# Normalisation phase re-tiled into half-size units: 256 rows per unit, eight slots, four PSUM tiles decoupled from the unit size

A Trainium2 kernel in raw Bass, reviewed for correctness before it was run.

## The reference

~~~python
import numpy as np
import jax
import jax.numpy as jnp
def _softmax(x, axis=-1):
    return jax.nn.softmax(x, axis=axis)
def _gelu(x):
    return jax.nn.gelu(x, approximate=True)
def _silu(x):
    return jax.nn.silu(x)
def _sigmoid(x):
    return jax.nn.sigmoid(x)
def _layernorm(x, axis=-1, eps=1e-5):
    m = jnp.mean(x, axis=axis, keepdims=True)
    v = jnp.var(x, axis=axis, keepdims=True)
    return (x - m) / jnp.sqrt(v + eps)
def _scatter_add(tgt, idx, src, axis=0):
    return tgt.at[idx].add(src)
def _segment_sum(src, seg, n):
    return jax.ops.segment_sum(src, seg, n)
kernel_name = 'mk_adj_resnorm_d1_adj_1024_13214b'
def setup_inputs(seed: int = 0):
    np.random.seed(seed)
    _w = jnp.asarray
    def _rec_inputs():
        import jax
        import jax.numpy as jnp
        _gk = jax.random.key(seed)
        x = -0.000125 + 0.9999 * jax.random.normal(jax.random.fold_in(_gk, 1), (16, 1024, 1024), jnp.float32)
        _a = jax.random.bernoulli(jax.random.fold_in(_gk, 2), 0.03125, (16, 1024, 1024))
        _a = jnp.logical_or(_a, jnp.swapaxes(_a, -1, -2))
        _a = jnp.logical_or(_a, jnp.eye(1024, dtype=bool))
        _af = _a.astype(jnp.float32)
        _af = _af * jax.random.uniform(jax.random.fold_in(_gk, 3), (16, 1024, 1024), jnp.float32, 0.05, 0.999994)
        adj = _af
        return x, adj
    x, adj = _rec_inputs()
    def _L0_gnn_setup():
        import jax, jax.numpy as jnp
        import numpy as np
        B, N, H, E = (64, 512, 1024, 4)
        BN_EPS = 1e-05
        key = jax.random.key(seed)
        ks = jax.random.split(key, 6)
        x = jax.random.normal(ks[0], (B, N, H), dtype=jnp.float32)
        adj = jax.random.uniform(ks[1], (B, N, N), dtype=jnp.float32)
        stdv = 1.0 / np.sqrt(H)
        expert_w = jax.random.uniform(ks[2], (E, H, H), minval=-stdv, maxval=stdv, dtype=jnp.float32)
        r_std = 1.0 / np.sqrt(H)
        router_w = jax.random.uniform(ks[3], (H, E), minval=-r_std, maxval=r_std, dtype=jnp.float32)
        router_b = jax.random.uniform(ks[4], (E,), minval=-r_std, maxval=r_std, dtype=jnp.float32)
        bn_gamma = jnp.ones((E, H), dtype=jnp.float32)
        bn_beta = jnp.zeros((E, H), dtype=jnp.float32)
        return {'x': x, 'adj': adj, 'router_w': router_w, 'router_b': router_b, 'expert_w': expert_w, 'bn_gamma': bn_gamma, 'bn_beta': bn_beta}
    _L0_gnn_all = _L0_gnn_setup()
    _L0_gnn_in = {k: v for k, v in _L0_gnn_all.items() if k in ('router_w', 'router_b', 'expert_w', 'bn_gamma', 'bn_beta', )}
    del _L0_gnn_all
    return {
        "x": x,
        "adj": adj,
        "L0_gnn_router_w": _L0_gnn_in["router_w"],
        "L0_gnn_router_b": _L0_gnn_in["router_b"],
        "L0_gnn_expert_w": _L0_gnn_in["expert_w"],
        "L0_gnn_bn_gamma": _L0_gnn_in["bn_gamma"],
        "L0_gnn_bn_beta": _L0_gnn_in["bn_beta"],
    }
def reference(x, adj, L0_gnn_router_w, L0_gnn_router_b, L0_gnn_expert_w, L0_gnn_bn_gamma, L0_gnn_bn_beta):
    import jax
    import jax.numpy as jnp
    def _L0_gnn_ref(x, adj, router_w, router_b, expert_w, bn_gamma, bn_beta):
        import jax, jax.numpy as jnp
        import numpy as np
        B, N, H, E = (64, 512, 1024, 4)
        BN_EPS = 1e-05
        scores = x.mean(axis=1) @ router_w + router_b
        top1 = jnp.argmax(scores, axis=-1)
        n_exp = expert_w.shape[0]
        W = expert_w[top1]
        support = jnp.einsum('bnh,bhk->bnk', x, W)
        out = jnp.einsum('bnm,bmk->bnk', adj, support)
        s = jax.ops.segment_sum(out.sum(axis=1), top1, num_segments=n_exp)
        ss = jax.ops.segment_sum((out * out).sum(axis=1), top1, num_segments=n_exp)
        cnt = jax.ops.segment_sum(jnp.ones_like(top1, dtype=out.dtype), top1, num_segments=n_exp) * out.shape[1]
        cnt = jnp.maximum(cnt, 1.0)[:, None]
        mean = s / cnt
        var = ss / cnt - mean * mean
        m = mean[top1][:, None, :]
        inv = jax.lax.rsqrt(var[top1][:, None, :] + BN_EPS)
        y = (out - m) * inv * bn_gamma[top1][:, None, :] + bn_beta[top1][:, None, :]
        return jax.nn.relu(y)
    x = _layernorm(x + _L0_gnn_ref(x, adj, L0_gnn_router_w, L0_gnn_router_b, L0_gnn_expert_w, L0_gnn_bn_gamma, L0_gnn_bn_beta), axis=-1)
    return x
_drawn_inputs = setup_inputs
def setup_inputs(seed=0):
    import zlib
    import numpy as np
    out = dict(_drawn_inputs(seed))
    spreads = {'L0_gnn_bn_gamma': (1.0, 0.2), 'L0_gnn_bn_beta': (0.0, 0.1)}
    factors = {}
    for name, (base, spread) in spreads.items():
        noise = np.random.default_rng([zlib.crc32(name.encode()), seed]).standard_normal(out[name].shape)
        drawn = base * np.exp(spread * noise) if base else spread * noise
        out[name] = jnp.asarray(drawn.astype(out[name].dtype))
    for name, factor in factors.items():
        out[name] = (out[name] * factor).astype(out[name].dtype)
    return out
~~~

## The kernel before

This version passed the check below.

~~~python
from contextlib import ExitStack
import concourse.bass as bass
from concourse import mybir
F32 = mybir.dt.float32
F32R = mybir.dt.float32r
U32 = mybir.dt.uint32
ALU = mybir.AluOpType
ACT = mybir.ActivationFunctionType
AX_X = mybir.AxisListType.X
P = 128
BANK = 512
BN_EPS = 1e-5
LN_EPS = 1e-5
def graph_layer(nc, x, adj, router_w, router_b, expert_w, bn_gamma, bn_beta, y):
    B, N, H = x.shape
    E = router_w.shape[1]
    K = expert_w.shape[2]
    C = H // P
    assert N == H == K and C == 8 and E == 4 and N == 2 * BANK
    STEPS = 2 * C
    PAIR = 2 * P
    PAIRS = C // 2
    PAIR_IN = 16 * 4
    QUAD = 4
    SCORES = 8
    GB = 2 * E * C
    QUADRANT = 32
    QUADS = P // QUADRANT
    adj_blocks = adj.rearrange("b (c i r) (j m) -> b c j r i m", i=QUADS, r=QUADRANT, j=QUADS)
    x_pairs = x.rearrange("b (j c r) (q h) -> b q j r c h", j=QUADS, r=QUADRANT, h=PAIR)
    w_pairs = expert_w.rearrange("e (c j r) (q k) -> e q j r c k", j=QUADS, r=QUADRANT, k=PAIR)
    outT = nc.dram_tensor("outT_scratch", (B, K, N), F32, kind="Internal").ap()
    outT_rows = outT.rearrange("b (c p) n -> b c p n", p=P)
    with ExitStack() as whole:
        def sem(name):
            return whole.enter_context(nc.semaphore(name))
        stats = whole.enter_context(nc.sbuf_tensor("stats", [P, B, C, 4, 3], F32))
        choice = whole.enter_context(nc.sbuf_tensor("choice", [1, B], F32))
        ones = whole.enter_context(nc.sbuf_tensor("ones", [P, P], F32))
        ident = whole.enter_context(nc.sbuf_tensor("ident", [P, P], F32))
        gb_rows = whole.enter_context(nc.sbuf_tensor("gb_rows", [GB, P], F32))
        carried = sem("carried")
        gb_in = sem("gb_in")
        ROWS = BANK
        TILES = ROWS // P
        UNITS = B * N // ROWS
        PER_GRAPH = N // ROWS
        SLOTS = 4
        EARLY = 2
        outT_units = outT.rearrange("b (c p) (u n) -> b u p c n", p=P, n=ROWS)
        x_units = x.rearrange("b (u t p) h -> (b u) p t h", t=TILES, p=P)
        y_units = y.rearrange("b (u t p) h -> (b u) p t h", t=TILES, p=P)
        at = nc.sbuf_base
        KEPT = C * N * 4
        UNIT = C * ROWS * 4
        whole.enter_context(nc.sbuf_tensor("adjT_or_units", [P, 2 * C * N], F32))
        adjT_hi = nc.alloc_sbuf_tensor_at("adjT_hi", [P, C, N], F32R, offset=at)
        adjT_lo = nc.alloc_sbuf_tensor_at("adjT_lo", [P, C, N], F32R, offset=at + KEPT)
        out_u = [nc.alloc_sbuf_tensor_at(f"out_u{i}", [P, C, ROWS], F32, offset=at + 2 * i * UNIT)
                 for i in range(EARLY)]
        x_u = [nc.alloc_sbuf_tensor_at(f"x_u{i}", [P, TILES, H], F32, offset=at + (2 * i + 1) * UNIT)
               for i in range(EARLY)]
        out_in = [sem(f"out_in{i}") for i in range(SLOTS)]
        x_in = [sem(f"x_in{i}") for i in range(SLOTS)]
        def load_unit(sp, graph, part, unit, slot):
            sp.dma_start(out_u[slot][:], outT_units[graph, part]).then_inc(out_in[slot], 16)
            sp.dma_start(x_u[slot][:], x_units[unit]).then_inc(x_in[slot], 16)
        with ExitStack() as ctx:
            def sb(name, shape, dt=F32):
                return ctx.enter_context(nc.sbuf_tensor(name, shape, dt))
            def psum(name, shape):
                return ctx.enter_context(nc.psum_tensor(name, shape, F32))
            zT_hi, zT_lo = sb("zT_hi", [P, C, N], F32R), sb("zT_lo", [P, C, N], F32R)
            raw = [sb(f"raw{i}", [P, C, PAIR]) for i in range(2)]
            st_hi = [sb(f"st_hi{i}", [P, C, P], F32R) for i in range(2)]
            st_lo = [sb(f"st_lo{i}", [P, C, P], F32R) for i in range(2)]
            adj_raw = [sb(f"adj_raw{i}", [P, QUADS, N // QUADS]) for i in range(QUAD)]
            turned = [sb(f"turned{i}", [P, C, P]) for i in range(2)]
            out_sb = [sb(f"out_sb{i}", [P, N]) for i in range(2)]
            x_sums = sb("x_sums", [P, H])
            x_mean = sb("x_mean", [P, C])
            r_w = sb("r_w", [P, C, SCORES])
            r_b = sb("r_b", [1, SCORES])
            scores = sb("scores", [1, SCORES])
            best = sb("best", [1, 8])
            best_at = sb("best_at", [1, 8], U32)
            acc = [psum(f"acc{i}", [P, N]) for i in range(2)]
            p_router = psum("p_router", [P, BANK])
            ones_ready = sem("ones_ready")
            ident_ready = sem("ident_ready")
            router_in = sem("router_in")
            raw_in = [sem(f"raw_in{i}") for i in range(2)]
            adj_in = [sem(f"adj_in{i}") for i in range(QUAD)]
            adj_first_in = [sem(f"adj_first_in{i}") for i in range(QUAD)]
            out_stored = [sem(f"out_stored{i}") for i in range(2)]
            st_hi_ready = sem("st_hi_ready")
            st_lo_ready = sem("st_lo_ready")
            products_done = sem("products_done")
            acc_free_act = sem("acc_free_act")
            acc_free_dve = sem("acc_free_dve")
            adj_turned = sem("adj_turned")
            adjT_hi_ready = sem("adjT_hi_ready")
            adjT_lo_ready = sem("adjT_lo_ready")
            out_copied = sem("out_copied")
            x_summed = sem("x_summed")
            x_totals = sem("x_totals")
            x_means = sem("x_means")
            scored = sem("scored")
            router_dve = sem("router_dve")
            chosen = sem("chosen")
            with nc.Block() as block:
                @block.sync
                def _(sp):
                    def load_quadrants(tile, src, landed):
                        for j in range(QUADS):
                            sp.dma_start(tile[j * QUADRANT:(j + 1) * QUADRANT], src[j]).then_inc(landed, 16)
                    for c in range(QUAD):
                        load_quadrants(adj_raw[c], adj_blocks[0, c], adj_first_in[c])
                        if c % 2:
                            load_quadrants(raw[c // 2], x_pairs[0, c // 2], raw_in[c // 2])
                    def load(pair, step, src):
                        sp.wait_ge(st_hi_ready, step - 2)
                        sp.wait_ge(st_lo_ready, step - 2)
                        load_quadrants(raw[pair % 2], src, raw_in[pair % 2])
                    def load_graph(b):
                        for q in range(2, PAIRS):
                            sp.wait_ge(x_summed, b * PAIRS + q - 1)
                            sp.sem_inc(carried, 1)
                            load(q, b * STEPS + 2 * q, x_pairs[b, q])
                        sp.wait_ge(chosen, b + 1)
                        sp.sem_inc(carried, 1)
                        e = sp.value_load(best_at[0:1, 0:1], min_val=0, max_val=E - 1)
                        for q in range(PAIRS):
                            load(q, b * STEPS + C + 2 * q, w_pairs[e, q])
                    with sp.Fori(0, B - 1) as b:
                        load_graph(b)
                        for q in range(2):
                            load(q, b * STEPS + STEPS + 2 * q, x_pairs[b + 1, q])
                    load_graph(B - 1)
                    sp.wait_ge(products_done, (B - 1) * STEPS + C)
                    for s in out_stored:
                        sp.wait_ge(s, 16 * (C // 2 + 1))
                    for slot in range(EARLY):
                        load_unit(sp, slot // PER_GRAPH, slot % PER_GRAPH, slot, slot)
                @block.gpsimd
                def _(pool):
                    pool.memset(ones[:], 1.0).then_inc(ones_ready, 1)
                    pool.memset(ident[:], 0.0).then_inc(ident_ready, 1)
                    pool.wait_ge(ident_ready, 1)
                    pool.affine_select(out=ident[:], in_=ident[:], compare_op=ALU.not_equal, fill=1.0, base=0,
                                       pattern=[[-1, P]], channel_multiplier=1).then_inc(ident_ready, 1)
                    def load_adj(block_no, slot, src):
                        pool.wait_ge(adj_turned, block_no - QUAD + 1)
                        for j in range(QUADS):
                            pool.dma_start(adj_raw[slot][j * QUADRANT:(j + 1) * QUADRANT],
                                           src[j]).then_inc(adj_in[slot], 16)
                    for c in range(QUAD, C):
                        load_adj(c, c - QUAD, adj_blocks[0, c])
                    with pool.Fori(1, B) as b:
                        for c in range(C):
                            load_adj(b * C + c, c % QUAD, adj_blocks[b, c])
                @block.tensor
                def _(pe):
                    pe.wait_ge(ones_ready, 1)
                    pe.wait_ge(ident_ready, 2)
                    def products(step, c, mv_hi, mv_lo, before_last=None):
                        pe.wait_ge(st_hi_ready, step + 1)
                        pe.wait_ge(st_lo_ready, step + 1)
                        pe.wait_ge(acc_free_act, step + 1)
                        pe.wait_ge(acc_free_dve, step + 1)
                        for t in range(C):
                            if t == C - 1 and before_last:
                                before_last()
                            for n, (st, mv) in enumerate(((st_hi, mv_hi), (st_hi, mv_lo), (st_lo, mv_hi))):
                                for half in range(N // BANK):
                                    cols = slice(half * BANK, (half + 1) * BANK)
                                    last = pe.matmul(acc[c % 2][:, cols], st[c % 2][:, t, :], mv[:, t, cols],
                                                     start=(t == 0 and n == 0), stop=(t == C - 1 and n == 2))
                        last.then_inc(products_done, 1)
                    with pe.Fori(0, B) as b:
                        pe.wait_ge(adjT_hi_ready, b * C + C)
                        pe.wait_ge(adjT_lo_ready, b * C + C)
                        for c in range(C):
                            if c == 5:
                                pe.wait_ge(x_summed, b * PAIRS + PAIRS)
                                for h in range(C):
                                    last = pe.matmul(p_router[:, h:h + 1], x_sums[:, h * P:(h + 1) * P],
                                                     ones[:, 0:1], start=True, stop=True)
                                last.then_inc(x_totals, 1)
                            if c == 6:
                                pe.wait_ge(x_means, b + 1)
                                for h in range(C):
                                    last = pe.matmul(p_router[0:1, 64:64 + SCORES], x_mean[:, h:h + 1], r_w[:, h, :],
                                                     start=(h == 0), stop=(h == C - 1))
                                last.then_inc(scored, 1)
                            products(b * STEPS + c, c, adjT_hi, adjT_lo)
                        with pe.Fori(0, C // QUAD) as quad:
                            for j in range(QUAD):
                                step = b * STEPS + C + quad * QUAD + j
                                def last_z():
                                    pe.wait_ge(acc_free_act, step + 2)
                                    pe.wait_ge(acc_free_dve, step + 2)
                                products(step, j, zT_hi, zT_lo, before_last=last_z)
                def block_of(c):
                    return slice(c * P, (c + 1) * P)
                @block.scalar
                def _(act):
                    act.dma_start(r_w[:, :, 0:E], router_w.rearrange("(c p) e -> p c e", p=P)).then_inc(router_in, 16)
                    act.dma_start(r_b[:, 0:E], router_b.rearrange("(a e) -> a e", a=1)).then_inc(router_in, 16)
                    for n, table in enumerate((bn_gamma, bn_beta)):
                        act.dma_start(gb_rows[n * E * C:(n + 1) * E * C, :],
                                      table.rearrange("e (c p) -> (e c) p", p=P)).then_inc(gb_in, 16)
                    act.sem_inc(acc_free_act, 2)
                    for s in out_stored:
                        act.sem_inc(s, 16)
                    def split_adj(block_no, slot, cols):
                        act.wait_ge(adj_turned, block_no + 1)
                        act.activation(adjT_hi[:, :, cols], turned[slot][:], ACT.Copy).then_inc(adjT_hi_ready, 1)
                    def split_stationary(slot, half, uses):
                        if half == 0:
                            act.wait_ge(raw_in[slot], PAIR_IN * uses)
                        act.activation(st_hi[half][:], raw[slot][:, :, half * P:(half + 1) * P],
                                       ACT.Copy).then_inc(st_hi_ready, 1)
                    for c in range(C):
                        split_adj(c, c % 2, block_of(c))
                        if c in (C - 4, C - 3):
                            split_stationary(0, c - C + 4, 1)
                    def z_chunks(b):
                        for c in range(C):
                            act.wait_ge(products_done, b * STEPS + c + 1)
                            act.activation(zT_hi[:, c, :], acc[c % 2][:], ACT.Copy).then_inc(acc_free_act, 1)
                            pair = c // 2 + 1
                            split_stationary(pair % 2, c % 2, b * PAIRS + pair // 2 + 1)
                    def out_chunk(b, quad, j, split_next=True, adj_next=True):
                        c = quad * QUAD + j
                        if adj_next:
                            split_adj(b * C + C + c, j % 2, bass.ds(c * P, P))
                        act.wait_ge(out_stored[j % 2], (b * (C // 2) + quad * (QUAD // 2) + j // 2 + 1) * 16)
                        act.wait_ge(products_done, b * STEPS + C + c + 1)
                        act.activation(out_sb[j % 2][:], acc[j % 2][:], ACT.Copy).then_inc(acc_free_act, 1)
                        if split_next:
                            pair = j // 2 + 1
                            split_stationary(pair % 2, j % 2, b * PAIRS + PAIRS // 2 + quad + pair // 2 + 1)
                        act.wait_ge(acc_free_act, b * STEPS + C + c + 3)
                        act.dma_start(outT_rows[b, c], out_sb[j % 2][:]).then_inc(out_stored[j % 2], 16)
                    with act.Fori(0, B - 1) as b:
                        z_chunks(b)
                        with act.Fori(0, C // QUAD) as quad:
                            for j in range(QUAD):
                                out_chunk(b, quad, j)
                    z_chunks(B - 1)
                    for c in range(C):
                        out_chunk(B - 1, c // QUAD, c % QUAD, split_next=c < C - 2, adj_next=False)
                    for s in out_stored:
                        act.wait_ge(s, 16 * (B * C // 2 + 1))
                @block.vector
                def _(dve):
                    dve.sem_inc(acc_free_dve, 2)
                    dve.wait_ge(router_in, 32)
                    for e in range(E, SCORES):
                        dve.tensor_copy(r_w[:, :, e:e + 1], r_w[:, :, E - 1:E])
                        dve.tensor_copy(r_b[:, e:e + 1], r_b[:, E - 1:E])
                    def turn_adj(slot, landed, uses, split_before=None):
                        if split_before is not None:
                            dve.wait_ge(adjT_lo_ready, split_before)
                        dve.wait_ge(landed[slot], PAIR_IN * uses)
                        dve.transpose(turned[slot % 2][:].rearrange("p c (i r) -> p c i r", r=QUADRANT),
                                      adj_raw[slot][:].rearrange("p i (c r) -> p c i r", r=QUADRANT)
                                      ).then_inc(adj_turned, 1)
                    def split_adj(block_no, slot, cols):
                        dve.wait_ge(adjT_hi_ready, block_no + 1)
                        dve.tensor_tensor(adjT_lo[:, :, cols], turned[slot][:], adjT_hi[:, :, cols].bitcast(F32),
                                          ALU.subtract).then_inc(adjT_lo_ready, 1)
                    def split_stationary(slot, half, step):
                        dve.wait_ge(st_hi_ready, step + 1)
                        dve.tensor_tensor(st_lo[half][:], raw[slot][:, :, half * P:(half + 1) * P],
                                          st_hi[half][:].bitcast(F32), ALU.subtract).then_inc(st_lo_ready, 1)
                    def sum_pair(pair, uses):
                        dve.wait_ge(raw_in[pair % 2], PAIR_IN * uses)
                        dve.tensor_reduce(x_sums[:, pair * PAIR:(pair + 1) * PAIR],
                                          raw[pair % 2][:].rearrange("p c h -> p h c"), AX_X,
                                          ALU.add).then_inc(x_summed, 1)
                    turn_adj(0, adj_first_in, 1)
                    for c in range(C):
                        if c + 1 < C:
                            turn_adj((c + 1) % QUAD, adj_first_in if c + 1 < QUAD else adj_in, 1, c if c else None)
                        split_adj(c, c % 2, block_of(c))
                        if c in (C - 3, C - 2):
                            split_stationary(0, c - C + 3, c - C + 3)
                    for pair in range(2):
                        sum_pair(pair, 1)
                    def z_chunks(b):
                        for c in range(C):
                            dve.wait_ge(acc_free_act, b * STEPS + c + 3)
                            dve.tensor_tensor(zT_lo[:, c, :], acc[c % 2][:], zT_hi[:, c, :].bitcast(F32),
                                              ALU.subtract).then_inc(acc_free_dve, 1)
                            split_stationary((c // 2 + 1) % 2, c % 2, b * STEPS + c + 2)
                            if c in (1, 3):
                                sum_pair(c // 2 + 2, b * PAIRS + 2)
                            if c == 4:
                                dve.wait_ge(x_totals, b + 1)
                                dve.tensor_scalar(x_mean[:], p_router[:, 0:C], 1.0 / N, None,
                                                  ALU.mult).then_inc(x_means, 1)
                            if c == 5:
                                dve.wait_ge(scored, b + 1)
                                dve.tensor_tensor(scores[:], p_router[0:1, 64:64 + SCORES], r_b[:],
                                                  ALU.add).then_inc(router_dve, 1)
                                dve.wait_ge(router_dve, 2 * b + 1)
                                dve.sem_inc(carried, 1)
                                dve.max(best[:], scores[:]).then_inc(router_dve, 1)
                                dve.wait_ge(router_dve, 2 * b + 2)
                                dve.sem_inc(carried, 1)
                                dve.max_index(best_at[:], best[:], scores[:]).then_inc(chosen, 1)
                                dve.wait_ge(chosen, b + 1)
                                dve.tensor_copy(choice[0:1, bass.ds(b, 1)], best_at[0:1, 0:1])
                    def out_chunk(b, quad, j, split_next=True, adj_next=True):
                        c = quad * QUAD + j
                        if adj_next:
                            turn_adj(j, adj_in, b * 2 + 1 + quad + 1, b * C + C + c - 1)
                            split_adj(b * C + C + c, j % 2, bass.ds(c * P, P))
                        dve.wait_ge(acc_free_act, b * STEPS + C + c + 3)
                        for half in range(N // BANK):
                            last = dve.bn_stats(
                                stats[:, b, c, 2 * half:2 * half + 2, :].rearrange("p g s -> p (g s)"),
                                acc[j % 2][:, half * BANK:(half + 1) * BANK])
                        last.then_inc(acc_free_dve, 1)
                        if split_next:
                            split_stationary((j // 2 + 1) % 2, j % 2, b * STEPS + C + c + 2)
                    with dve.Fori(0, B - 1) as b:
                        z_chunks(b)
                        with dve.Fori(0, C // QUAD) as quad:
                            for j in range(QUAD):
                                out_chunk(b, quad, j)
                        for pair in range(2):
                            sum_pair(pair, b * PAIRS + PAIRS + 1)
                    z_chunks(B - 1)
                    for c in range(C):
                        out_chunk(B - 1, c // QUAD, c % QUAD, split_next=c < C - 2, adj_next=False)
        STORES = 2
        STORED = 16 * STORES
        GROUP = N // 4
        with ExitStack() as ctx:
            def sb(name, shape, dt=F32):
                return ctx.enter_context(nc.sbuf_tensor(name, shape, dt))
            out_u += [sb(f"out_u{i}", [P, C, ROWS]) for i in range(EARLY, SLOTS)]
            x_u += [sb(f"x_u{i}", [P, TILES, H]) for i in range(EARLY, SLOTS)]
            tile_ps = [ctx.enter_context(nc.psum_tensor(f"tile_ps{i}", [P, K], F32)) for i in range(TILES)]
            choice_all = sb("choice_all", [P, B])
            is_expert = sb("is_expert", [P, E, B])
            per_count = sb("per_count", [P, E])
            squares = sb("squares", [P, B, C, 4])
            sum_1, sum_2 = sb("sum_1", [P, B, C]), sb("sum_2", [P, B, C])
            masked = sb("masked", [P, E * B * C])
            mean, var = sb("mean", [P, E, C]), sb("var", [P, E, C])
            mean_sq = sb("mean_sq", [P, E, C])
            gamma_beta = sb("gamma_beta", [P, 2, E, C])
            scale, shift = sb("scale", [P, B, C]), sb("shift", [P, B, C])
            ln_stats = sb("ln_stats", [P, TILES, 2, 6])
            ln_var_eps = sb("ln_var_eps", [P, TILES])
            minus_half = sb("minus_half", [P, E, C])
            ln_mv = sb("ln_mv", [P, TILES, 2])
            ln_scale = [sb(f"ln_scale{i}", [P, TILES]) for i in range(SLOTS)]
            ln_shift = [sb(f"ln_shift{i}", [P, TILES]) for i in range(SLOTS)]
            y_stored = [sem(f"y_stored{i}") for i in range(SLOTS)]
            tables_in_ps = sem("tables_in_ps")
            bn_steps = sem("bn_steps")
            bn_ready = sem("bn_ready")
            relu_done = sem("relu_done")
            tile_turned = sem("tile_turned")
            tile_added = sem("tile_added")
            ln_taken = sem("ln_taken")
            half_ready = sem("half_ready")
            ln_aggregated = sem("ln_aggregated")
            bn_var = sem("bn_var")
            bn_inverse = sem("bn_inverse")
            ln_var = sem("ln_var")
            ln_inverse = sem("ln_inverse")
            ln_ready = sem("ln_ready")
            y_ready = sem("y_ready")
            with nc.Block() as block:
                @block.sync
                def _(sp):
                    for slot in range(EARLY, SLOTS):
                        load_unit(sp, slot // PER_GRAPH, slot % PER_GRAPH, slot, slot)
                    with sp.Fori(0, UNITS // SLOTS - 1) as i:
                        for slot in range(SLOTS):
                            sp.wait_ge(tile_turned, (i * SLOTS + slot + 1) * TILES)
                            sp.wait_ge(y_stored[slot], (i + 1) * STORED)
                            load_unit(sp, (i + 1) * (SLOTS // PER_GRAPH) + slot // PER_GRAPH, slot % PER_GRAPH,
                                      (i + 1) * SLOTS + slot, slot)
                @block.gpsimd
                def _(pool):
                    pool.memset(minus_half[:], -0.5).then_inc(half_ready, 1)
                    pool.wait_ge(half_ready, 1)
                    pool.wait_ge(bn_var, 1)
                    pool.tensor_tensor(var[:], var[:], minus_half[:], ALU.pow).then_inc(bn_inverse, 1)
                    with pool.Fori(0, UNITS // SLOTS) as i:
                        for slot in range(SLOTS):
                            pool.wait_ge(ln_var, i * SLOTS + slot + 1)
                            pool.tensor_tensor(ln_scale[slot][:], ln_var_eps[:], minus_half[:, 0, 0:TILES],
                                               ALU.pow).then_inc(ln_inverse, 1)
                @block.tensor
                def _(pe):
                    pe.matmul(tile_ps[3][:, 0:B], ones[0:1, :], choice[:], start=True, stop=True).then_inc(tables_in_ps, 1)
                    pe.wait_ge(gb_in, 32)
                    pe.transpose(tile_ps[3][:, BANK:BANK + GB], gb_rows[:], ident[0:GB, 0:GB]).then_inc(tables_in_ps, 1)
                    pe.wait_ge(bn_ready, 1)
                    with pe.Fori(0, UNITS // SLOTS) as i:
                        for slot in range(SLOTS):
                            pe.wait_ge(relu_done, i * SLOTS + slot + 1)
                            for t in range(TILES):
                                pe.wait_ge(tile_added, (i * SLOTS + slot) * TILES + t + 1)
                                for c in range(C):
                                    last = pe.transpose(tile_ps[t][:, c * P:(c + 1) * P],
                                                        out_u[slot][:, c, t * P:(t + 1) * P], ident[:])
                                last.then_inc(tile_turned, 1)
                @block.scalar
                def _(act):
                    act.wait_ge(bn_ready, 1)
                    def relu(graph, slot, uses):
                        act.wait_ge(out_in[slot], 16 * uses)
                        act.sem_inc(carried, 1)
                        for c in range(C):
                            last = act.activation(out_u[slot][:, c, :], out_u[slot][:, c, :], ACT.Relu,
                                                  bias=shift[:, graph, c:c + 1], scale=scale[:, graph, c:c + 1])
                        last.then_inc(relu_done, 1)
                    def normalise_and_store(unit, slot):
                        act.wait_ge(ln_ready, unit + 1)
                        for part in range(STORES):
                            tiles = range(part * TILES // STORES, (part + 1) * TILES // STORES)
                            for t in tiles:
                                last = act.activation(x_u[slot][:, t, :], x_u[slot][:, t, :], ACT.Identity,
                                                      bias=ln_shift[slot][:, t:t + 1],
                                                      scale=ln_scale[slot][:, t:t + 1])
                            last.then_inc(y_ready, 1)
                            act.wait_ge(y_ready, unit * STORES + part + 1)
                            act.dma_start(y_units[unit][:, tiles.start:tiles.stop],
                                          x_u[slot][:, tiles.start:tiles.stop]).then_inc(y_stored[slot], 16)
                    relu(0, 0, 1)
                    with act.Fori(0, UNITS // SLOTS - 1) as i:
                        for slot in range(SLOTS):
                            ahead = slot + 1
                            relu(i * (SLOTS // PER_GRAPH) + ahead // PER_GRAPH, ahead % SLOTS, i + ahead // SLOTS + 1)
                            normalise_and_store(i * SLOTS + slot, slot)
                    for unit in range(UNITS - SLOTS, UNITS):
                        ahead = unit + 1
                        if ahead < UNITS:
                            relu(ahead // PER_GRAPH, ahead % SLOTS, ahead // SLOTS + 1)
                        normalise_and_store(unit, unit % SLOTS)
                    for s in y_stored:
                        act.wait_ge(s, STORED * (UNITS // SLOTS))
                @block.vector
                def _(dve):
                    done = [0]
                    def then(instruction):
                        done[0] += 1
                        instruction.then_inc(bn_steps, 1)
                        dve.wait_ge(bn_steps, done[0])
                    means, sq_devs = stats[:, :, :, :, 1], stats[:, :, :, :, 2]
                    dve.tensor_reduce(sum_1[:], means, AX_X, ALU.add)
                    then(dve.tensor_tensor(squares[:], means, means, ALU.mult))
                    then(dve.scalar_tensor_tensor(out=squares[:], in0=squares[:], scalar=float(GROUP), in1=sq_devs,
                                                  op0=ALU.mult, op1=ALU.add))
                    then(dve.tensor_reduce(sum_2[:], squares[:], AX_X, ALU.add))
                    dve.wait_ge(tables_in_ps, 1)
                    then(dve.tensor_copy(choice_all[:], tile_ps[3][:, 0:B]))
                    for e in range(E):
                        last = dve.tensor_scalar(is_expert[:, e, :], choice_all[:], float(e), None, ALU.is_equal)
                    then(last)
                    then(dve.tensor_reduce(per_count[:], is_expert[:], AX_X, ALU.add))
                    then(dve.tensor_scalar(per_count[:], per_count[:], float(N), 1.0, ALU.mult, ALU.max))
                    then(dve.reciprocal(per_count[:], per_count[:]))
                    by_expert = masked[:].rearrange("p (e b c) -> p e b c", e=E, b=B)
                    of_graph = is_expert[:].unsqueeze(3).to_broadcast([P, E, B, C])
                    count_of = per_count[:].unsqueeze(2).to_broadcast([P, E, C])
                    for total, moment, unit in ((sum_1, mean, float(GROUP)), (sum_2, var, 1.0)):
                        then(dve.tensor_tensor(by_expert, total[:].unsqueeze(1).to_broadcast([P, E, B, C]),
                                               of_graph, ALU.mult))
                        then(dve.tensor_reduce(moment[:], by_expert.rearrange("p e b c -> p e c b"), AX_X, ALU.add))
                        then(dve.scalar_tensor_tensor(out=moment[:], in0=moment[:], scalar=unit, in1=count_of,
                                                      op0=ALU.mult, op1=ALU.mult))
                    then(dve.tensor_tensor(mean_sq[:], mean[:], mean[:], ALU.mult))
                    then(dve.tensor_tensor(var[:], var[:], mean_sq[:], ALU.subtract))
                    dve.tensor_scalar(var[:], var[:], BN_EPS, None, ALU.add).then_inc(bn_var, 1)
                    dve.wait_ge(bn_inverse, 1)
                    dve.wait_ge(tables_in_ps, 2)
                    then(dve.tensor_copy(gamma_beta[:].rearrange("p g e c -> p (g e c)"),
                                         tile_ps[3][:, BANK:BANK + GB]))
                    then(dve.tensor_tensor(var[:], var[:], gamma_beta[:, 0], ALU.mult))
                    then(dve.tensor_tensor(mean[:], mean[:], var[:], ALU.mult))
                    then(dve.tensor_tensor(mean[:], gamma_beta[:, 1], mean[:], ALU.subtract))
                    by_graph = masked[:].rearrange("p (b c e) -> p b c e", e=E, b=B)
                    expert_of = is_expert[:].rearrange("p e b -> p b e").unsqueeze(2).to_broadcast([P, B, C, E])
                    for table, own in ((var, scale), (mean, shift)):
                        then(dve.tensor_tensor(by_graph, expert_of,
                                               table[:].rearrange("p e c -> p c e").unsqueeze(1).to_broadcast([P, B, C, E]),
                                               ALU.mult))
                        then(dve.tensor_reduce(own[:], by_graph, AX_X, ALU.add))
                    dve.sem_inc(tile_added, TILES)
                    dve.sem_inc(bn_ready, 1)
                    with dve.Fori(0, UNITS // SLOTS) as i:
                        for slot in range(SLOTS):
                            unit = i * SLOTS + slot
                            dve.wait_ge(x_in[slot], (i + 1) * 16)
                            for t in range(TILES):
                                dve.wait_ge(tile_turned, unit * TILES + t + 1)
                                dve.tensor_tensor(x_u[slot][:, t, :], x_u[slot][:, t, :], tile_ps[t][:],
                                                  ALU.add).then_inc(tile_added, 1)
                                dve.wait_ge(tile_added, unit * TILES + TILES + t + 1)
                                for half in range(H // BANK):
                                    last = dve.bn_stats(ln_stats[:, t, half, :],
                                                        x_u[slot][:, t, half * BANK:(half + 1) * BANK])
                                last.then_inc(ln_taken, 1)
                            dve.wait_ge(ln_taken, unit * TILES + TILES)
                            dve.sem_inc(carried, 1)
                            for t in range(TILES):
                                last = dve.bn_aggr(ln_mv[:, t, :], ln_stats[:, t].rearrange("p a s -> p (a s)"))
                            last.then_inc(ln_aggregated, 1)
                            dve.wait_ge(ln_aggregated, unit + 1)
                            dve.tensor_scalar(ln_var_eps[:], ln_mv[:, :, 1], LN_EPS, None,
                                              ALU.add).then_inc(ln_var, 1)
                            dve.wait_ge(ln_inverse, unit + 1)
                            dve.scalar_tensor_tensor(out=ln_shift[slot][:], in0=ln_mv[:, :, 0], scalar=-1.0,
                                                     in1=ln_scale[slot][:], op0=ALU.mult,
                                                     op1=ALU.mult).then_inc(ln_ready, 1)
INPUTS = ["x", "adj", "L0_gnn_router_w", "L0_gnn_router_b", "L0_gnn_expert_w", "L0_gnn_bn_gamma", "L0_gnn_bn_beta"]
def kernel(**inputs):
    import numpy as np
    import concourse.bacc as bacc
    from concourse.bass_utils import run_bass_kernel_spmd
    nc = bacc.Bacc("TRN2", target_bir_lowering=False, num_devices=1)
    arrays, args = {}, []
    for name in INPUTS:
        a = np.ascontiguousarray(inputs[name])
        arrays[f"in_{name}"] = a
        args.append(nc.dram_tensor(f"in_{name}", a.shape, mybir.dt.from_np(a.dtype), kind="ExternalInput").ap())
    y = nc.dram_tensor("out_y", inputs["x"].shape, F32, kind="ExternalOutput").ap()
    graph_layer(nc, *args, y)
    return run_bass_kernel_spmd(nc, [arrays], core_ids=[0]).results[0]["out_y"]
~~~

## The change

The second phase applies BatchNorm and ReLU, adds the transposed result to x, and runs LayerNorm on units of rows. The change halves a unit from 512 to 256 rows and doubles the slots from four to eight, of which four are loaded early into the space of the adjacency tiles. This makes the pipeline finer at the same SBUF cost. The four PSUM tiles become a rotation of their own, `TILES_PS`, indexed by the running tile number, and each unit is stored with one DMA.

~~~diff
--- before.py
+++ after.py
@@ -40,14 +40,14 @@
         ident = whole.enter_context(nc.sbuf_tensor("ident", [P, P], F32))
         gb_rows = whole.enter_context(nc.sbuf_tensor("gb_rows", [GB, P], F32))
         carried = sem("carried")
         gb_in = sem("gb_in")
-        ROWS = BANK
+        ROWS = 2 * P
         TILES = ROWS // P
         UNITS = B * N // ROWS
         PER_GRAPH = N // ROWS
-        SLOTS = 4
-        EARLY = 2
+        SLOTS = 8
+        EARLY = 4
         outT_units = outT.rearrange("b (c p) (u n) -> b u p c n", p=P, n=ROWS)
         x_units = x.rearrange("b (u t p) h -> (b u) p t h", t=TILES, p=P)
         y_units = y.rearrange("b (u t p) h -> (b u) p t h", t=TILES, p=P)
         at = nc.sbuf_base
@@ -335,17 +335,18 @@
                             sum_pair(pair, b * PAIRS + PAIRS + 1)
                     z_chunks(B - 1)
                     for c in range(C):
                         out_chunk(B - 1, c // QUAD, c % QUAD, split_next=c < C - 2, adj_next=False)
-        STORES = 2
+        TILES_PS = 4
+        STORES = 1
         STORED = 16 * STORES
         GROUP = N // 4
         with ExitStack() as ctx:
             def sb(name, shape, dt=F32):
                 return ctx.enter_context(nc.sbuf_tensor(name, shape, dt))
             out_u += [sb(f"out_u{i}", [P, C, ROWS]) for i in range(EARLY, SLOTS)]
             x_u += [sb(f"x_u{i}", [P, TILES, H]) for i in range(EARLY, SLOTS)]
-            tile_ps = [ctx.enter_context(nc.psum_tensor(f"tile_ps{i}", [P, K], F32)) for i in range(TILES)]
+            tile_ps = [ctx.enter_context(nc.psum_tensor(f"tile_ps{i}", [P, K], F32)) for i in range(TILES_PS)]
             choice_all = sb("choice_all", [P, B])
             is_expert = sb("is_expert", [P, E, B])
             per_count = sb("per_count", [P, E])
             squares = sb("squares", [P, B, C, 4])
@@ -409,10 +410,11 @@
                         for slot in range(SLOTS):
                             pe.wait_ge(relu_done, i * SLOTS + slot + 1)
                             for t in range(TILES):
                                 pe.wait_ge(tile_added, (i * SLOTS + slot) * TILES + t + 1)
+                                ps = tile_ps[(slot * TILES + t) % TILES_PS]
                                 for c in range(C):
-                                    last = pe.transpose(tile_ps[t][:, c * P:(c + 1) * P],
+                                    last = pe.transpose(ps[:, c * P:(c + 1) * P],
                                                         out_u[slot][:, c, t * P:(t + 1) * P], ident[:])
                                 last.then_inc(tile_turned, 1)
                 @block.scalar
                 def _(act):
@@ -495,19 +497,20 @@
                         then(dve.tensor_tensor(by_graph, expert_of,
                                                table[:].rearrange("p e c -> p c e").unsqueeze(1).to_broadcast([P, B, C, E]),
                                                ALU.mult))
                         then(dve.tensor_reduce(own[:], by_graph, AX_X, ALU.add))
-                    dve.sem_inc(tile_added, TILES)
+                    dve.sem_inc(tile_added, TILES_PS)
                     dve.sem_inc(bn_ready, 1)
                     with dve.Fori(0, UNITS // SLOTS) as i:
                         for slot in range(SLOTS):
                             unit = i * SLOTS + slot
                             dve.wait_ge(x_in[slot], (i + 1) * 16)
                             for t in range(TILES):
                                 dve.wait_ge(tile_turned, unit * TILES + t + 1)
-                                dve.tensor_tensor(x_u[slot][:, t, :], x_u[slot][:, t, :], tile_ps[t][:],
+                                dve.tensor_tensor(x_u[slot][:, t, :], x_u[slot][:, t, :],
+                                                  tile_ps[(slot * TILES + t) % TILES_PS][:],
                                                   ALU.add).then_inc(tile_added, 1)
-                                dve.wait_ge(tile_added, unit * TILES + TILES + t + 1)
+                                dve.wait_ge(tile_added, unit * TILES + TILES_PS + t + 1)
                                 for half in range(H // BANK):
                                     last = dve.bn_stats(ln_stats[:, t, half, :],
                                                         x_u[slot][:, t, half * BANK:(half + 1) * BANK])
                                 last.then_inc(ln_taken, 1)
~~~

## The check

The check is the build for the chip, then a run in the instruction-level simulator with its race detector on. The run must end, and the outputs must be finite and agree with the reference within bounds. The ways it can end:

A. it passes
B. a data race: two accesses to the same memory (SBUF, PSUM or DRAM) that nothing orders, a PSUM bank conflict among them
C. a semaphore race: a wait that different increments can meet, or an increment or clear that is not ordered with a wait and can change what the wait sees
D. deadlock or hang: instructions wait on each other for ever, whether the build finds the cycle, the simulator stops, or the run times out
E. NaN or inf turns up in an output or on the way
F. wrong values: finite, but they differ from the reference by more than the check allows
G. a read of memory that was never written or still holds another tile's data, or an access out of bounds
H. the build refuses the kernel: no space, an operand or instruction that the hardware rules do not allow, or a check of the builder such as low-precision accumulation
I. the chip stops the program with an error

## The review, before the run

**Constants.** ROWS = 256, TILES = 2, UNITS = 64, PER_GRAPH = 4, SLOTS = 8, EARLY = 4, and UNITS // SLOTS = 8 trips.

**PSUM rotation (highest risk).** Let g = unit·2 + t. PE writes `tile_ps[(slot * TILES + t) % TILES_PS]`. One trip advances g by 16, a multiple of 4, so this index is g % 4 on every trip, and DVE uses the same expression.
- `dve.sem_inc(tile_added, TILES_PS)` gives 4 credits. After the add of tile k the count is k + 5.
- PE waits for g + 1 before tile g, so tile g − 4, the previous user of that PSUM tile, has been added.
- DVE waits for `tile_turned` ≥ g + 1 before reading.
- DVE's wait on its own add is `unit * TILES + TILES_PS + t + 1` = g + 5, exactly the count after that add. Leaving TILES here would have passed two adds early, but the line was changed.
- Four [128, 1024] fp32 tiles take 16 KiB per partition, all of PSUM as before. Each tile owns two banks, so PE and DVE meet in a bank only through these semaphores.
- `tile_ps[3]` still exists for the choice and gamma/beta tables. PE waits for `bn_ready` before reusing it.

**Early slots.** UNIT = 8·256·4 = 8 KiB. `x_u` is 2·1024·4 = 8 KiB as well. The last early tensor, `x_u3`, covers 56–64 KiB of the 64 KiB `adjT_or_units`. The loads wait for `products_done` ≥ (B−1)·STEPS + C, after the last adjT read. They also wait for `out_stored` ≥ 80 on both semaphores, which means graph 0 is stored. Slots 0–3 are graph 0, parts 0–3, so no other graph is read early.

**SP reloads.** Slots 4–7 are graph 1. In the loop the graph is (i+1)·2 + slot//4, at most 15, and the unit is at most 63. `out_u` reuse waits for `tile_turned` ≥ (unit+1)·2. `x_u` reuse waits for `y_stored[slot]` ≥ 16(i+1), which matches one store per unit with STORES = 1. Each slot has its own load semaphores with one load in flight, so partial DMA increments of two loads cannot mix.

**ACT.** `ahead` runs 1..8. The graph i·2 + ahead//4 and the slot ahead % 8 are right, including ahead = 8. The tail covers units 56–63. `y_ready` rises once per unit and is waited at unit + 1. The store range is tiles 0..2, the whole unit. The final `y_stored` wait is 16·8 = 128, matching eight stores per slot.

**Small LayerNorm buffers.**
- `ln_stats` is rewritten only after `ln_aggregated`.
- `ln_var_eps` is rewritten only after `ln_inverse`.
- `ln_scale[slot]` and `ln_shift[slot]` are rewritten after `x_in[slot]` of the next trip. That load follows `y_stored`, hence ACT's reads.
- `minus_half[:, 0, 0:TILES]` is [P, 2] and matches both operands of the pow.

**Deadlock.** ACT runs relu(u+1) before normalising u. At slot 7 it needs slot 0 reloaded. That reload needs unit 8i turned and stored, and both happened at the start of the trip. DVE waits, through other engines, on ACT's normalise of earlier units only. No cycle was found.

**Space.** The late slots take 4·(8+8) = 64 KiB, as before. About 71 semaphores are held, against the 256 on the core, of which some are reserved.

**Phase 1 and numerics.** BANK remains 512 in phase 1, and ROWS is used only for units. The LayerNorm statistics are still two 512-column chunks per row, so the arithmetic per element is unchanged. The rearranges stay consistent: four units of 256 rows span exactly one graph.

**Least trust.** The `tile_added` credit scheme deserves the least trust, because the unit's tile count and the PSUM depth are now different numbers. All four uses agree. A remote second is register pressure from eight unrolled slots, but the distinct relu graph indices per trip are still three.

Chances: A 93%, B 2%, C 1%, D 1%, E 0.5%, F 1%, G 0.5%, H 1%, I 0%.
Forecast: A

## The result

The version passed the check.

## Which parts matter

Each of these was run through the same check:

- the change without its part at lines 44 to 44 (from `ROWS = BANK`) of the kernel before: failed with a data race ("RaceCondition: Single-core race (core 0) / WRITE(out_u2_53) without proper synchronization with prior op READ(zT_hi) which is PE instruction #12305, but this WRITE is only synchronized with PE instructions through #12256. The current op is SDMA packets on HWDGE queue of SP (qSPDynamicHW) engines 0,1,2,3,4,5,6,7,8,9,10,11,12,13,14,15 (#532 on engine 0). / Prior Instruction I-1313 :  PE Matmult wait:S[acc_free_dve]>=R[PE_tmp_1299] out=[dt.float32@acc1_set:[[1024, 128], [1, 512]]] in=[dt.float32r@zT_hi_set:[[8192, 128], [1, 512]], dt.float32r@st_hi1_set:[[1")
- the change without its part at lines 347 to 347 (from `tile_ps = [ctx.enter_context(nc.psum_tensor(f"tile_ps{i}", [P, K], F32`) of the kernel before: was refused by the build ("IndexError: list index out of range /   line 541, in kernel: graph_layer(nc, *args, y) /   line 403, in graph_layer: @block.tensor")
- the change without its part at lines 499 to 509 (from `dve.sem_inc(tile_added, TILES)`) of the kernel before: gave wrong values ("output 0 (16, 1024, 1024): relative error 5.075e-01 (under 2e-2 is asked for); farthest at (14, 832, 976): -1.3557415008544922 for 5.191961765289307")

## Why

The change makes two numbers differ that used to be equal: a unit now has TILES = 2 tiles, and the PSUM rotation is TILES_PS = 4 deep. It also doubles the slots while halving each unit. It holds because every place that used the old shared number now uses the right one of the two.

**PSUM rotation.** Let g = unit·2 + t.
- PE writes `tile_ps[(slot * TILES + t) % TILES_PS]` and DVE reads the same expression. A trip covers 16 tiles, a multiple of 4, so the index is g % 4 on every trip.
- `dve.sem_inc(tile_added, TILES_PS)` gives four credits. PE's wait for g + 1 therefore means that tile g − 4, the last user of that PSUM tile, has been added.
- DVE's wait for `tile_turned` ≥ `unit * TILES + t + 1` orders its read after PE's writes.

The run without lines 499 to 509 kept PE's four-deep rotation but put DVE back on `tile_ps[t]` with TILES credits. Its credit and its own wait still agree: the count after add g is g + 3, and g + 3 is waited for. PE's write of tile g + 2 still follows the add of tile g. No race is expected, and none was reported.

On odd slots, however, PE fills tiles 2 and 3 while DVE reads 0 and 1, which hold the unit before. The reported point fits: row 832 of graph 14 lies in part 3, unit 59, slot 3, an odd slot.

**DVE's own wait.** `dve.wait_ge(tile_added, unit * TILES + TILES_PS + t + 1)` is g + 5, the count just after that add.
- With TILES there, and four credits, the wait is for g + 3. The count is g + 4 before the add, so `bn_stats` could read `x_u` too early (not run).
- With TILES credits and the new wait, DVE would wait for two adds that come later in its own stream, and would hang (not run).

**PSUM allocation.** `range(TILES_PS)` keeps four tiles. With `range(TILES)` there would be two, and the first use in the PE block is `tile_ps[3]`. The build stopped in that block with "IndexError: list index out of range".

**Early slots.** With ROWS = 256 a unit is 8 KiB. Four early pairs take 4·2·8 = 64 KiB, exactly the size of `adjT_or_units`. The wait `products_done` ≥ `(B - 1) * STEPS + C` covers the last reads of adjT, but not the later reads of zT.

Without line 44 a unit is 16 KiB and `out_u2` starts at 64 KiB, past that region. The run reported `WRITE(out_u2_53)` unsynchronised with `READ(zT_hi)`.

**Early source.** PER_GRAPH = 4 makes the four early units the four parts of graph 0, which is what the `out_stored` wait of `16 * (C // 2 + 1)` covers. A fifth early unit would read graph 1, which that `out_stored` count alone does not cover, and its buffers would start past the 64 KiB region (not run).

**Stores.** STORES = 1 gives one 16-count store per unit. SP's `(i + 1) * STORED` and ACT's final `STORED * (UNITS // SLOTS)` = 128 follow from the same constant.

**Not settled.** The run on lines 499 to 509 moved credit, index and wait together, so none is isolated. SLOTS, EARLY and STORES were not left out one by one. No timing is shown, so any gain in speed is open.

## On a chip

No run on a chip is shown. The Trainium skill's PSUM page says that two engines on one bank and quadrant at once raise an error. By the code, PE and DVE meet in a bank in the unit loop only behind `tile_turned` and `tile_added`, and for the tables in `tile_ps[3]` behind `tables_in_ps` and `bn_ready`, but the pass does not measure that on silicon, nor whether eight smaller slots are faster.

## The review in hindsight

The forecast was right. The deciding step was to number the tiles with g and to count both sides of the rotation: "After the add of tile k the count is k + 5", PE's g + 1, and DVE's g + 5. The review also named the slip in DVE's wait with its correct size, two adds early.

Its choice of the place to trust least, the `tile_added` scheme with unit size and PSUM depth now different, was sound. Leaving out the DVE side of that area gave wrong values. That failure, by the code, comes from the index rather than from the credits; the review had covered the index with "DVE uses the same expression".

The space check, "covers 56–64 KiB of the 64 KiB", has no slack left over, and the run without line 44 shows what happens past that edge. The remark that `tile_ps[3]` still exists matches the build error of the run with two tiles.

One small gap: `ln_mv` was not listed among the LayerNorm buffers. It is written and read on DVE alone, with `ln_aggregated` between write and read and the next unit's `ln_taken` wait between the last read and the rewrite, so nothing hung on it.

## What to carry to other kernels

When a change splits one constant into two, such as tiles per unit and depth of a PSUM rotation, list every use of the old one and decide for each which it meant: allocation, index on both engines, initial credit and each wait. A consistent credit does not protect against two engines indexing the rotation differently: that can give wrong values without a race report. When buffers are laid over an older region by offset, multiply out unit size by count against the region's size, and check that the wait in front covers the last reader and the last writer of every byte.
